# A change to a kernel

A Trainium2 kernel in raw Bass. Each change is traced through the code before it is run; then its result is given, and at the end why.

## The inputs

From the reference program:

~~~python
kernel_name = 'mk_vit_tower_d1_tok_img256_r4_06f017'
~~~

The reference program's inputs, by name, type and shape:

~~~text
x: float32 [32, 3, 64, 64]
L0_tok_W: float32 [64, 768]
L0_tok_b: float32 [64]
L0_attn_ln_g: float32 [64]
L0_attn_ln_b: float32 [64]
L0_attn_w_qkv: float32 [64, 768]
L0_attn_w_out: float32 [256, 64]
L0_attn_b_out: float32 [64]
L0_attn_res_kernel: float32 [8, 1, 33, 1]
L0_ffn_Wg: float32 [64, 8]
L0_ffn_bg: float32 [8]
L0_ffn_W1: float32 [8, 64, 128]
L0_ffn_b1: float32 [8, 128]
L0_ffn_W2: float32 [8, 128, 64]
L0_ffn_b2: float32 [8, 64]
~~~

## The kernel

This version passes the check below. Parts that the changes do not touch are left out, as marked.

~~~python
from contextlib import ExitStack
import numpy as np
import concourse.bass as bass
from concourse import mybir
F32 = mybir.dt.float32
BF16 = mybir.dt.bfloat16
F16 = mybir.dt.float16
ALU = mybir.AluOpType
ACT = mybir.ActivationFunctionType
AX = mybir.AxisListType.X
IMAGES = 32
TOKENS = 16
PADS = 112
ROWS = TOKENS + 1
PER_TILE = 7
TILES = -(-IMAGES // PER_TILE)
D = 64
HEADS = 8
DH = 32
CHUNKS = 6
EXPERTS = 8
HIDDEN = 128
ITERS = 6
EPS = 1e-5
BLOCKS = [min(PER_TILE, IMAGES - PER_TILE * t) for t in range(TILES)]
R = [ROWS * n for n in BLOCKS]
OFF = [ROWS * PER_TILE * t for t in range(TILES)]
RMAX = R[0]
ALL_ROWS = ROWS * IMAGES
C = HEADS * ROWS
WIDE = 128
S = 256.0
FAR = float(2.0 ** 100)
# ... lines 34 to 36 left out
CST = dict(ident=128, blocks=RMAX, wcol=ROWS, wsym=ROWS, eye=ROWS, selw=PER_TILE,
           before=EXPERTS * EXPERTS, farl=RMAX, farr=RMAX)
def starts(widths):
    out, at = {}, 0
    for name, w in widths.items():
        out[name] = (at, at + w)
        at += w
    return out, at
def vit_layer(nc, x_in, p128_in, p65_in, p119_in, b2_in, cst_in, out):
    with ExitStack() as ctx:
        def sb(name, shape, dt=F32):
            return ctx.enter_context(nc.sbuf_tensor(name, shape, dt))
        def sem(name):
            return ctx.enter_context(nc.semaphore(name))
# ... lines 51 to 60 left out
        def v128(name):
            return p128[:, col128[name][0]:col128[name][1]]
        def v65(name, rows=D):
            return p65[0:rows, col65[name][0]:col65[name][1]]
        def v119(name):
            return p119[:, col119[name][0]:col119[name][1]]
        def const(name, rows=128):
            return cst[0:rows, colc[name][0]:colc[name][1]]
# ... lines 69 to 96 left out
        score = sb("score", [RMAX, 2, HEADS, ROWS])
        smax = sb("smax", [RMAX, 2, HEADS])
        e = sb("e", [RMAX, 2, HEADS, ROWS])
        z = sb("z", [RMAX, 2, HEADS])
        rz = sb("rz", [RMAX, 2, HEADS])
        a = sb("a", [RMAX, TILES, HEADS, ROWS])
        peaks = sb("peaks", [RMAX, 2, TILES])
        colw = sb("colw", [PER_TILE, TILES, HEADS, ROWS])
        peak = sb("peak", [RMAX, 2])
        peak2 = sb("peak2", [2, 1])
        peakd = sb("peakd", [2, 2])
        scale = sb("scale", [RMAX, 1])
        rscale = sb("rscale", [RMAX, 1])
        ones2 = sb("ones2", [2, RMAX])
        bd = sb("bd", [RMAX, TILES, 2, HEADS, WIDE], F16)
        qbd = sb("qbd", [RMAX, TILES, 2, HEADS, WIDE], F16)
        aT = sb("aT", [RMAX, TILES, 2, HEADS, WIDE], F16)
        a16 = sb("a16", [RMAX, TILES, 2, HEADS, ROWS], F16)
        x16 = sb("x16", [RMAX, TILES, 2, HEADS, ROWS], F16)
        q16 = sb("q16", [RMAX, TILES, 2, HEADS, ROWS], F16)
        times = sb("times", [128, 3, 128], F16)
        blocks16 = sb("blocks16", [RMAX, RMAX], F16)
        ident16 = sb("ident16", [128, 128], F16)
        v3 = sb("v3", [RMAX, TILES, 3, HEADS * D], BF16)
        vrest = sb("vrest", [RMAX, 2, HEADS * D])
        toepbd = sb("toepbd", [RMAX, HEADS, RMAX])
        xm = sb("xm", [RMAX, TILES, HEADS, ROWS])
        yv3 = sb("yv3", [RMAX, 2, 3, HEADS * D], BF16)
        yvrest = sb("yvrest", [RMAX, 2, HEADS * D])
        farl = sb("farl", [128, RMAX], BF16)
        farr = sb("farr", [128, 4, RMAX], BF16)
        zn = sb("zn", [RMAX, TILES, D])
        zT = sb("zT", [128, TILES, RMAX])
        gate = sb("gate", [RMAX, EXPERTS])
        ahead = sb("ahead", [RMAX, 2, EXPERTS, EXPERTS])
        rank = sb("rank", [RMAX, EXPERTS])
        pick = sb("pick", [RMAX, TILES, EXPERTS])
        pickT = sb("pickT", [128, 2, RMAX])
        pickTb = sb("pickTb", [128, 2, RMAX], BF16)
        onehot = sb("onehot", [128, EXPERTS, HIDDEN], BF16)
        hid = sb("hid", [HIDDEN, 2, EXPERTS, RMAX])
        hidm = sb("hidm", [HIDDEN, 2, EXPERTS, RMAX])
        ps = ctx.enter_context(nc.psum_tensor("ps", [128, 8, 512], F32))
        def bank(b, rows, cols):
            return ps[0:rows, b, 0:cols]
        B_EMB, B_K, B_V = 0, 1, 2
        B_COLS, AT_COLS = 0, D
        B_SCORE = 3
        B_XT, B_GRAM, B_Q, AT_Q = 5, 5, 5, 256
        B_AT = 6
        B_WVO, B_PEAK, B_TOEP, B_IDLE = 3, 0, 1, 7
        def B_ITER(t): return 2 + t
        def B_YV(t): return t % 2
        def B_FFN(t): return t % 2
        B_ATT, B_MISC, B_UP, B_PICK = 2, 3, 4, 6
        x_in_sem = [sem(f"x_loaded{t}") for t in range(TILES)]
# ... lines 153 to 159 left out
            "score_done", "cols_done", "gram_done", "at_done"))
        toep_done, peakT_done, peakb_done = sem("toep_done"), sem("peakT_done"), sem("peakb_done")
        q_made, x_made = sem("q_made"), sem("x_made")
        yv_done, att_done, zt_done, gate_done = (sem(n) for n in ("yv_done", "att_done", "zt_done", "gate_done"))
        up_done, pickT_done, pickb_done, ffn_done = (sem(n) for n in (
            "up_done", "pickT_done", "pickb_done", "ffn_done"))
        dve_step = sem("dve_step")
        conv_read, base_complete = sem("conv_read"), sem("base_complete")
        setup_done, choose_step = sem("setup_done"), sem("choose_step")
        emb_read, arg_ready, xc_ready = sem("emb_read"), sem("arg_ready"), sem("xc_ready")
        k_ready, score_ready, score_read = sem("k_ready"), sem("score_ready"), sem("score_read")
        a_ready, abd_ready = sem("a_ready"), sem("abd_ready")
        peak_ready, peakd_ready = sem("peak_ready"), sem("peakd_ready")
        ah_ready = sem("ah_ready")
        abd_act_ready = sem("abd_act_ready")
        al_ready = sem("al_ready")
        xh_ready, xl_ready, xbd_ready, xbd_act_ready = (sem(n) for n in (
            "xh_ready", "xl_ready", "xbd_ready", "xbd_act_ready"))
        qh_ready, ql_ready, qbd_ready, qbd_act_ready = (sem(n) for n in (
            "qh_ready", "ql_ready", "qbd_ready", "qbd_act_ready"))
        scale_ready = sem("scale_ready")
        v_cut, v_cut_step = sem("v_cut"), sem("v_cut_step")
        yv1_ready, yvrest_ready, yv2_ready, yv3_ready = (sem(n) for n in (
            "yv1_ready", "yvrest_ready", "yv2_ready", "yv3_ready"))
        h2_read, arg2_ready, zn_ready = sem("h2_read"), sem("arg2_ready"), sem("zn_ready")
        gate_read, pick_ready, pickT_ready, hidm_ready, res_ready = (sem(n) for n in (
            "gate_read", "pick_ready", "pickT_ready", "hidm_ready", "res_ready"))
        wvo_ready, xnT_ready, qk_ready, v_ready, e_ready = (sem(n) for n in (
            "wvo_ready", "xnT_ready", "qk_ready", "v_ready", "e_ready"))
        cols_ready, gram_read, at_ready = sem("cols_ready"), sem("gram_read"), sem("at_ready")
        zT_ready, hid_ready = sem("zT_ready"), sem("hid_ready")
        pool_setup, rstd_ready, rstd2_ready, base_ready, base_step = (sem(n) for n in (
            "pool_setup", "rstd_ready", "rstd2_ready", "base_ready", "base_step"))
        def x_tile(t, c):
            at = CHUNKS * OFF[t] + c * R[t]
            return x_sb[:, at:at + R[t]]
        def blocks(t, ap):
            return ap[:, :, None, :].broadcast_to([R[t], ap.shape[1], BLOCKS[t], ROWS])
        def mask(t, heads=HEADS):
            m = const("blocks", R[t])[:, 0:R[t]].rearrange("p (g c) -> p g c", c=ROWS)
            return m[:, None, :, :].broadcast_to([R[t], heads, BLOCKS[t], ROWS])
        def spread(engine_tt, dst, src, t, n):
            r = slice(0, R[t])
            shape = [R[t], 2 * HEADS, n, ROWS]
            m = blocks16[r, 0:n * ROWS].rearrange("p (g c) -> p g c", c=ROWS)
            return engine_tt(
                dst[r, t, :, :, 0:n * ROWS].rearrange("p s h (g c) -> p (s h) g c", c=ROWS),
                src[r, t].rearrange("p s h c -> p (s h) c")[:, :, None, :].broadcast_to(shape),
                m[:, None, :, :].broadcast_to(shape), ALU.mult)
        def by_image(ap):
            return ap.rearrange("p h (g c) -> p h g c", c=ROWS)
        ACT_BLOCKS = [2] * (TILES - 1) + [1]
        block = ctx.enter_context(nc.Block())
        fills = [("exponent", exponent[:], -0.5), ("xnT", xnT[:], 0.0), ("p65", p65[D:, :], 0.0),
                 ("wvo", wvo[D:, :], 0.0), ("kT", kT[:], 0.0),
                 ("peaks", peaks[:], 0.0), ("ones2", ones2[:], S ** -0.5), ("zero", zero[:], 0.0),
                 ("bd", bd[:, 0:TILES - 1, :, :, RMAX:], 0.0), ("bd", bd[:, TILES - 1, :, :, R[-1]:], 0.0),
                 ("b2", b2[:], 0.0), ("pickT", pickT[:], 0.0), ("pickTb", pickTb[:], 0.0),
                 ("aT", aT[:, 0:TILES - 1, :, :, RMAX:], 0.0), ("aT", aT[:, TILES - 1, :, :, R[-1]:], 0.0),
                 ("zT", zT[D:, :, :], 0.0), ("zT", zT[D:D + 1, :, :], 1.0),
                 ("v", v[64:RMAX, TILES - 1, :], 0.0), ("base", base[64:RMAX, TILES - 1, :], 0.0),
                 ("qbd", qbd[:, 0:TILES - 1, :, :, RMAX:], 0.0), ("qbd", qbd[:, TILES - 1, :, :, R[-1]:], 0.0)]
        def filled(name):
            return max(n + 1 for n, fill in enumerate(fills) if fill[0] == name)
        @block.sync
        def _(sp):
            sp.dma_start(p128[:, 0:CHUNKS * D], p128_in[:, 0:CHUNKS * D]).then_inc(tokw_loaded, 16)
            for t in range(TILES):
                cols = slice(CHUNKS * OFF[t], CHUNKS * (OFF[t] + R[t]))
                sp.dma_start(x_sb[:, cols], x_in[:, cols]).then_inc(x_in_sem[t], 16)
            sp.dma_start(p119[:, D:], p119_in[:, D:]).then_inc(p119_loaded, 16)
# ... lines 231 to 242 left out
        def _(pool):
            def fill(n):
                if n:
                    pool.wait_ge(pool_setup, n)
                nc.gpsimd.memset(fills[n][1], fills[n][2]).then_inc(pool_setup, 1)
            def rstd_of(t):
                r = slice(0, R[t])
                pool.wait_ge(arg_ready, 2 * (t + 1))
                nc.gpsimd.tensor_tensor(rstd[r, t, :], powarg[r, t, :], exponent[r, :],
                                        ALU.pow).then_inc(rstd_ready, 1)
# ... lines 253 to 255 left out
            def base_of(t):
                r = slice(0, R[t])
                if t == 0:
                    pool.wait_ge(p119_loaded, 16)
                pool.wait_ge(xc_ready, 2 * (t + 1))
                nc.gpsimd.tensor_tensor(base[r, t, :], h[r, t, :], v119("bout")[r, :],
                                        ALU.add).then_inc(base_step, 1)
                pool.wait_ge(base_step, t + 1)
                nc.gpsimd.tensor_tensor(base[r, t, :], base[r, t, :], h2[r, t, :],
                                        ALU.add).then_inc(base_ready, 1)
            def cut_v(t):
                r = slice(0, R[t])
                no_v = zero[r, 0:1].broadcast_to([R[t], HEADS * D])
                pool.wait_ge(v_ready, t + 1)
                nc.gpsimd.tensor_tensor(v3[r, t, 0], v[r, t], no_v, ALU.add).then_inc(v_cut_step, 1)
                pool.wait_ge(v_cut_step, 3 * t + 1)
                nc.gpsimd.tensor_tensor(vrest[r, t % 2], v[r, t], v3[r, t, 0], ALU.subtract).then_inc(v_cut_step, 1)
                pool.wait_ge(v_cut_step, 3 * t + 2)
                nc.gpsimd.tensor_tensor(v3[r, t, 1], vrest[r, t % 2], no_v, ALU.add).then_inc(v_cut_step, 1)
                pool.wait_ge(v_cut_step, 3 * t + 3)
                nc.gpsimd.tensor_tensor(v3[r, t, 2], vrest[r, t % 2], v3[r, t, 1], ALU.subtract).then_inc(v_cut, 1)
            pool.wait_ge(pool_setup, group_ends[0])
            rstd_of(0)
# ... lines 279 to 290 left out
            pool.wait_ge(base_ready, TILES)
            nc.gpsimd.tensor_tensor(base[:, :, :], base[:, :, :], conv[:, :, :], ALU.add).then_inc(base_complete, 1)
            def third_yv(t):
                r, p = slice(0, R[t]), t % 2
                pool.wait_ge(yv2_ready, t + 1)
                nc.gpsimd.tensor_tensor(yv3[r, p, 2], yvrest[r, p], yv3[r, p, 1], ALU.subtract
                                        ).then_inc(yv3_ready, 1)
# ... lines 298 to 307 left out
        def _(act):
# ... lines 309 to 317 left out
            def turned(t):
                if t == 0:
                    act.wait_ge(p65_loaded, 16)
                    act.wait_ge(pool_setup, filled("xnT"))
                act.wait_ge(xt_done, t + 1)
                cols = slice(OFF[t], OFF[t] + R[t])
                nc.scalar.activation(
                    xnT[0:D, cols].rearrange("p (n s) -> p n s", s=ROWS)[:, :, 1:ROWS],
                    bank(B_XT, D, R[t]).rearrange("p (n s) -> p n s", s=ROWS)[:, :, 1:ROWS],
                    ACT.Identity, bias=ln[:, 1:2], scale=ln[:, 0:1]).then_inc(xnT_ready, 1)
            def q_k_out(t):
                p = t % 2
# ... lines 330 to 340 left out
                nc.scalar.activation(qT[:, p, :, 0:R[t]],
                                     ps[:, B_Q, AT_Q:AT_Q + 2 * R[t]].rearrange("p (c n) -> p c n", c=2),
                                     ACT.Copy, scale=DH ** -0.5).then_inc(qk_ready, 1)
            def v_out(t):
                r = slice(0, R[t])
                if t == TILES - 1:
                    act.wait_ge(pool_setup, filled("v"))
                act.wait_ge(v_done, t + 1)
                nc.scalar.copy(v[r, t, :], bank(B_V, R[t], HEADS * D)).then_inc(v_ready, 1)
            def softmax_exp(t):
                act.wait_ge(score_ready, t + 1)
                nc.scalar.activation(e[0:R[t], t % 2], score[0:R[t], t % 2], ACT.Exp).then_inc(e_ready, 1)
            def spread_last(dst, src, t):
                r = slice(0, R[t])
                for g in range(BLOCKS[t] - ACT_BLOCKS[t], BLOCKS[t]):
                    last = nc.scalar.activation(
                        dst[r, t, :, :, ROWS * g:ROWS * g + ROWS].rearrange("p s h c -> p (s h) c"),
                        src[r, t].rearrange("p s h c -> p (s h) c"), ACT.Copy,
                        scale=const("blocks", R[t])[:, ROWS * g:ROWS * g + 1])
                return last
            def spread_a(t):
                if t == 0:
                    act.wait_ge(cst_loaded, 16)
                act.wait_ge(al_ready, t + 1)
                spread_last(bd, a16, t).then_inc(abd_act_ready, 1)
            def columns_out(t):
                act.wait_ge(cols_done, t + 1)
                nc.scalar.copy(colw[0:BLOCKS[t], t], ps[0:BLOCKS[t], B_COLS, AT_COLS:AT_COLS + C].rearrange(
                    "p (h c) -> p h c", c=ROWS)).then_inc(cols_ready, 1)
            def gram_out(t):
                act.wait_ge(gram_done, t + 1)
                nc.scalar.copy(xm[0:R[t], t], bank(B_GRAM, R[t], C).rearrange(
                    "p (h c) -> p h c", c=ROWS)).then_inc(gram_read, 1)
            def turned_a(t, part):
                if t == 0 and part == 0:
                    act.wait_ge(pool_setup, filled("aT"))
                act.wait_ge(at_done, 2 * t + part + 1)
                nc.scalar.copy(aT[0:R[t], t, part, :, 0:R[t]],
                               ps[0:R[t], B_AT + part, :].bitcast(F16).rearrange("p (h n) -> p h n", h=HEADS)[:, :, 0:R[t]]
                               ).then_inc(at_ready, 1)
            act.wait_ge(pool_setup, filled("wvo"))
# ... lines 382 to 385 left out
                    turned(s)
                if s >= 2:
                    spread_a(s - 2)
                if 1 <= s <= TILES:
                    softmax_exp(s - 1)
                if s >= 2:
                    columns_out(s - 2)
                    gram_out(s - 2)
                    turned_a(s - 2, 0)
                if s < TILES:
                    q_k_out(s)
                if s >= 2:
                    turned_a(s - 2, 1)
                if s < TILES:
                    v_out(s)
            def start_x(t):
                r = slice(0, R[t])
                nc.scalar.activation(x16[r, t, 0], xm[r, t], ACT.Copy, scale=rscale[r, 0:1]).then_inc(xh_ready, 1)
            def first_x(t, count):
                r = slice(0, R[t])
                act.wait_ge(x_made, count)
                nc.scalar.activation(x16[r, t, 0], ps[r, B_ITER(t), C:2 * C].rearrange("p (h c) -> p h c", c=ROWS),
                                     ACT.Copy, scale=-0.25 / S).then_inc(xh_ready, 1)
            def spread_x(t, count):
                act.wait_ge(xl_ready, count)
                spread_last(bd, x16, t).then_inc(xbd_act_ready, 1)
            def first_q(t, count):
                r = slice(0, R[t])
                act.wait_ge(q_made, count)
                nc.scalar.activation(q16[r, t, 0], ps[r, B_ITER(t), 0:C].rearrange("p (h c) -> p h c", c=ROWS),
                                     ACT.Copy, scale=1.0 / S).then_inc(qh_ready, 1)
            def spread_q(t, count):
                act.wait_ge(ql_ready, count)
                spread_last(qbd, q16, t).then_inc(qbd_act_ready, 1)
            act.wait_ge(scale_ready, 1)
            for t in range(TILES):
                start_x(t)
                if t >= 1:
                    spread_x(t - 1, t)
            act.wait_ge(toep_done, 1)
            nc.scalar.copy(conv[:, :, :], bank(B_TOEP, RMAX, TILES * D).rearrange("p (t d) -> p t d", t=TILES)
                           ).then_inc(conv_read, 1)
            with act.Fori(0, ITERS) as it:
                for t in range(TILES):
                    first_q(t, it * TILES + (t + 1))
                    if t == 0:
                        spread_x(TILES - 1, it * TILES + TILES)
                    else:
                        spread_q(t - 1, it * TILES + t)
                for t in range(TILES):
                    first_x(t, it * TILES + (t + 1))
                    if t == 0:
                        spread_q(TILES - 1, it * TILES + TILES)
                    else:
                        spread_x(t - 1, it * TILES + (TILES + t))
            def first_yv(t):
                act.wait_ge(yv_done, t + 1)
                if t >= 2:
                    act.wait_ge(att_done, t - 1)
                nc.scalar.activation(yv3[0:R[t], t % 2, 0], bank(B_YV(t), R[t], HEADS * D), ACT.Copy,
                                     scale=1.0 / S).then_inc(yv1_ready, 1)
            def second_yv(t):
                act.wait_ge(yvrest_ready, t + 1)
                nc.scalar.copy(yv3[0:R[t], t % 2, 1], yvrest[0:R[t], t % 2]).then_inc(yv2_ready, 1)
            def gelu(t, half):
                act.wait_ge(up_done, 2 * t + half + 1)
                if t >= 2 and half == 0:
                    act.wait_ge(hidm_ready, 2 * (t - 1))
                nc.scalar.activation(hid[:, t % 2, 4 * half:4 * half + 4, 0:R[t]],
                                     bank(B_UP + half, HIDDEN, 4 * R[t]).rearrange("p (e n) -> p e n", e=4),
                                     ACT.Gelu).then_inc(hid_ready, 1)
            def pick_out(t):
                p = t % 2
                act.wait_ge(pickT_done, t + 1)
                if t >= 2:
                    act.wait_ge(ffn_done, t - 1)
                src = bank(B_MISC, EXPERTS, R[t])
                nc.scalar.copy(pickTb[0:EXPERTS, p, 0:R[t]], src).then_inc(pickT_ready, 1)
                nc.scalar.copy(pickT[0:EXPERTS, p, 0:R[t]], src).then_inc(pickT_ready, 1)
            def z_out(t):
                act.wait_ge(zt_done, t + 1)
                nc.scalar.copy(zT[0:D, t, 0:R[t]], bank(B_MISC, D, R[t])).then_inc(zT_ready, 1)
# ... lines 468 to 485 left out
        def _(dve):
            steps = [0]
            def own(instruction):
                steps[0] += 1
                instruction.then_inc(dve_step, 1)
                dve.wait_ge(dve_step, steps[0])
            tt, ts, stt = nc.vector.tensor_tensor, nc.vector.tensor_scalar, nc.vector.scalar_tensor_tensor
            def layernorm_stats(t, src):
                r = slice(0, R[t])
                own(nc.vector.bn_stats(stats[r, t, :], src))
                own(nc.vector.bn_aggr(moments[r, t, :], stats[r, t, :]))
            def masks():
                dve.wait_ge(cst_loaded, 16)
                nc.vector.tensor_copy(farl[:, :], const("farl")).then_inc(setup_done, 1)
                nc.vector.tensor_copy(farr[:, :, :], const("farr")[:, None, :].broadcast_to([128, 4, RMAX])
                                      ).then_inc(setup_done, 1)
                nc.vector.tensor_copy(blocks16[:, :], const("blocks", RMAX)).then_inc(setup_done, 1)
                nc.vector.tensor_copy(ident16[:, :], ident).then_inc(setup_done, 1)
            def other_constants():
                nc.vector.tensor_copy(onehot[:, :, :],
                                      ident[:, 0:EXPERTS][:, :, None].broadcast_to([128, EXPERTS, HIDDEN])).then_inc(setup_done, 1)
                dve.wait_ge(p119_loaded, 16)
                tt(by_image(toepbd[:, :, :]), blocks(0, toep), mask(0), ALU.mult).then_inc(setup_done, 1)
                for n, factor in enumerate((-3.5 * S, 2.75 * S, -3.375 * S)):
                    ts(times[:, n, :], ident, factor, None, ALU.mult).then_inc(setup_done, 1)
            def embed(t):
                r = slice(0, R[t])
                if t == 0:
                    dve.wait_ge(tokb_loaded, 16)
                dve.wait_ge(emb_done, t + 1)
                tt(h[r, t, :], bank(B_EMB, R[t], D), v119("tokb")[r, :], ALU.add).then_inc(emb_read, 1)
                dve.wait_ge(emb_read, t + 1)
                layernorm_stats(t, h[r, t, :])
                ts(powarg[r, t, 0:1], moments[r, t, 1:2], EPS, None, ALU.add).then_inc(arg_ready, 1)
                ts(powarg[r, t, 1:2], moments[r, t, 1:2], 1.0 + EPS, EPS * EPS, ALU.mult, ALU.add
                   ).then_inc(arg_ready, 1)
            def normalise(t):
                r = slice(0, R[t])
                dve.wait_ge(rstd_ready, t + 1)
                ts(xc[r, t, :], h[r, t, :], moments[r, t, 0:1], rstd[r, t, 1:2], ALU.subtract, ALU.mult
                   ).then_inc(xc_ready, 1)
                ts(h2[r, t, :], h[r, t, :], moments[r, t, 0:1], rstd[r, t, 0:1], ALU.subtract, ALU.mult
                   ).then_inc(xc_ready, 1)
            def scores_out(t):
# ... lines 530 to 541 left out
                tt(score[r, p], score[r, p], smax[r, p, :, None].broadcast_to([R[t], HEADS, ROWS]),
                   ALU.subtract).then_inc(score_ready, 1)
            def softmax(t):
                r = slice(0, R[t])
# ... lines 546 to 552 left out
                own(tt(e[r, p], e[r, p], rz[r, p, :, None].broadcast_to([R[t], HEADS, ROWS]), ALU.mult))
                tt(a[r, t], e[r, p], wsym, ALU.mult).then_inc(a_ready, 1)
                own(nc.vector.tensor_reduce(z[r, p, :], e[r, p], AX, ALU.add))
                dve.wait_ge(a_ready, 2 * t + 1)
                nc.vector.tensor_copy(a16[r, t, 0], a[r, t]).then_inc(ah_ready, 1)
                nc.vector.tensor_reduce(peaks[r, 0, t:t + 1], z[r, p, :], AX, ALU.max).then_inc(a_ready, 1)
            def spread_a(t):
                r = slice(0, R[t])
                if t == 0:
                    dve.wait_ge(setup_done, 4)
                dve.wait_ge(ah_ready, t + 1)
                tt(a16[r, t, 1], a[r, t], a16[r, t, 0], ALU.subtract).then_inc(al_ready, 1)
                dve.wait_ge(al_ready, t + 1)
                spread(tt, bd, a16, t, BLOCKS[t] - ACT_BLOCKS[t]).then_inc(abd_ready, 1)
            def column_peaks(tiles, rows):
                n = len(tiles)
                t0 = tiles[0]
                pads = colw[0:rows, t0:t0 + n, :, 0:1].rearrange("p t h c -> p (t h) c")
                own(ts(pads, pads, PADS ** -0.5, None, ALU.mult))
                own(nc.vector.tensor_reduce(peaks[0:rows, 1, t0:t0 + n],
                                            colw[0:rows, t0:t0 + n].rearrange("p t h c -> p t (h c)"),
                                            AX, ALU.max))
# ... lines 575 to 588 left out
                if 1 <= s <= TILES:
                    if s == 1:
                        dve.wait_ge(pool_setup, filled("peaks"))
                    softmax(s - 1)
            dve.wait_ge(cols_ready, TILES - 1)
            dve.wait_ge(a_ready, 2 * TILES)
            column_peaks(range(TILES - 1), PER_TILE)
            dve.wait_ge(cols_ready, TILES)
            column_peaks([TILES - 1], BLOCKS[-1])
            nc.vector.tensor_reduce(peak[:, :], peaks[:, :, :], AX, ALU.max).then_inc(peak_ready, 1)
            dve.wait_ge(peakT_done, 1)
            own(nc.vector.tensor_reduce(peak2[:, :], bank(B_PEAK, 2, RMAX), AX, ALU.max))
            ts(peakd[:, :], ident[0:2, 0:2], peak2[:, 0:1], None, ALU.mult).then_inc(peakd_ready, 1)
            dve.wait_ge(peakb_done, 1)
            own(nc.vector.tensor_reduce(scale[:, :], bank(B_PEAK, RMAX, 2), AX, ALU.mult))
            nc.vector.reciprocal(rscale[:, :], scale[:, :]).then_inc(scale_ready, 1)
            def start_x(t):
                r = slice(0, R[t])
                dve.wait_ge(xh_ready, t + 1)
                stt(x16[r, t, 1], xm[r, t], rscale[r, 0:1], x16[r, t, 0], ALU.mult, ALU.subtract
                    ).then_inc(xl_ready, 1)
            def second_x(t, count):
                r = slice(0, R[t])
                dve.wait_ge(xh_ready, count)
                stt(x16[r, t, 1], ps[r, B_ITER(t), C:2 * C].rearrange("p (h c) -> p h c", c=ROWS), -0.25 / S,
                    x16[r, t, 0], ALU.mult, ALU.subtract).then_inc(xl_ready, 1)
            def spread_x(t, count):
                dve.wait_ge(xl_ready, count)
                spread(tt, bd, x16, t, BLOCKS[t] - ACT_BLOCKS[t]).then_inc(xbd_ready, 1)
            def second_q(t, count):
                r = slice(0, R[t])
                dve.wait_ge(qh_ready, count)
                stt(q16[r, t, 1], ps[r, B_ITER(t), 0:C].rearrange("p (h c) -> p h c", c=ROWS), 1.0 / S,
                    q16[r, t, 0], ALU.mult, ALU.subtract).then_inc(ql_ready, 1)
            def spread_q(t, count):
                dve.wait_ge(ql_ready, count)
                spread(tt, qbd, q16, t, BLOCKS[t] - ACT_BLOCKS[t]).then_inc(qbd_ready, 1)
            dve.wait_ge(scale_ready, 1)
            dve.wait_ge(gram_read, TILES)
            dve.wait_ge(at_done, 2 * TILES)
            for t in range(TILES):
                start_x(t)
                if t >= 1:
                    spread_x(t - 1, t)
            with dve.Fori(0, ITERS) as it:
                for t in range(TILES):
                    second_q(t, it * TILES + (t + 1))
                    if t == 0:
                        spread_x(TILES - 1, it * TILES + TILES)
                    else:
                        spread_q(t - 1, it * TILES + t)
                for t in range(TILES):
                    second_x(t, it * TILES + (TILES + t + 1))
                    if t == 0:
                        spread_q(TILES - 1, it * TILES + TILES)
                    else:
                        spread_x(t - 1, it * TILES + (TILES + t))
            def rest_of_yv(t):
                r = slice(0, R[t])
                p = t % 2
                dve.wait_ge(yv1_ready, t + 1)
                if t >= 2:
                    dve.wait_ge(yv3_ready, t - 1)
                stt(yvrest[r, p], bank(B_YV(t), R[t], HEADS * D), 1.0 / S, yv3[r, p, 0], ALU.mult, ALU.subtract
                    ).then_inc(yvrest_ready, 1)
            def attention_out(t):
                r = slice(0, R[t])
                dve.wait_ge(att_done, t + 1)
                nc.vector.tensor_reduce(att[r], bank(B_ATT, R[t], 3 * D).rearrange("p (j d) -> p d j", j=3),
                                        AX, ALU.add).then_inc(h2_read, 1)
                dve.wait_ge(h2_read, t + 1)
                if t == 0:
                    dve.wait_ge(base_complete, 1)
                own(tt(h2[r, t, :], base[r, t, :], att[r], ALU.add))
                layernorm_stats(t, h2[r, t, :])
                ts(powarg[r, t, 0:1], moments[r, t, 1:2], EPS, None, ALU.add).then_inc(arg2_ready, 1)
            def normalise_h2(t):
                r = slice(0, R[t])
                dve.wait_ge(rstd2_ready, t + 1)
                ts(zn[r, t, :], h2[r, t, :], moments[r, t, 0:1], rstd[r, t, 0:1], ALU.subtract, ALU.mult
                   ).then_inc(zn_ready, 1)
            def choose(t):
# ... lines 671 to 679 left out
                own(tt(tied, other, mine, ALU.is_equal))
                own(tt(tied, tied, const("before", R[t]).rearrange("p (e j) -> p e j", e=EXPERTS), ALU.mult))
                dve.wait_ge(choose_step, t + 1)
                own(nc.vector.tensor_reduce(rank[r, :], ahead[r].rearrange("p k e j -> p e k j"),
                                            mybir.AxisListType.XY, ALU.add))
                ts(pick[r, t, :], rank[r, :], 2.0, None, ALU.is_lt).then_inc(pick_ready, 1)
            def pick_hidden(t, half):
                p = t % 2
                dve.wait_ge(pickb_done, 2 * t + half + 1)
                dve.wait_ge(hid_ready, 2 * t + half + 1)
                if t >= 2:
                    dve.wait_ge(ffn_done, t - 1)
                tt(hidm[:, p, 4 * half:4 * half + 4, 0:R[t]], hid[:, p, 4 * half:4 * half + 4, 0:R[t]],
                   bank(B_PICK + half, HIDDEN, 4 * R[t]).rearrange("p (e n) -> p e n", e=4), ALU.mult
                   ).then_inc(hidm_ready, 1)
            def result(t):
                r = slice(0, R[t])
                dve.wait_ge(ffn_done, t + 1)
                tt(res[r, t, :], h2[r, t, :], bank(B_FFN(t), R[t], D), ALU.add).then_inc(res_ready, 1)
            rest_of_yv(0)
            spread_x(TILES - 1, (ITERS + 1) * TILES)
            r = slice(0, R[0])
            dve.wait_ge(yv2_ready, 1)
            tt(yv3[r, 0, 2], yvrest[r, 0], yv3[r, 0, 1], ALU.subtract).then_inc(yv3_ready, 1)
            rest_of_yv(1)
            for s in range(1, TILES + 2):
# ... lines 706 to 718 left out
        def _(pe):
            mm = nc.tensor.matmul
            def parts_product(out, stationary, moving):
                steps = [(stationary[:, i], moving[:, j]) for i in range(stationary.shape[1])
                         for j in range(moving.shape[1])]
                for i, (lhsT, rhs) in enumerate(steps):
                    last = mm(out, lhsT, rhs, start=(i == 0), stop=(i == len(steps) - 1))
                return last
            def w_v_w_out():
                pe.wait_ge(wv_loaded, 16)
                for c in range(2):
                    last = mm(ps[0:D, B_WVO, c * 4 * D:(c + 1) * 4 * D], wvT[:, c, :], woutbd[:, c, :],
                              start=True, stop=True)
                last.then_inc(wvo_done, 1)
            def embed(t):
                pe.wait_ge(x_in_sem[t], 16)
                if t == 0:
                    pe.wait_ge(tokw_loaded, 16)
                if t >= 1:
                    pe.wait_ge(emb_read, t)
                if t >= 4:
                    pe.wait_ge(cols_ready, t - 3)
                for c in range(CHUNKS):
                    last = mm(bank(B_EMB, R[t], D), x_tile(t, c), tokw[:, c, :],
                              start=(c == 0), stop=(c == CHUNKS - 1))
                last.then_inc(emb_done, 1)
            def turn(t):
                pe.wait_ge(xc_ready, 2 * t + 1)
                if t == 0:
                    pe.wait_ge(cst_loaded, 16)
                if t >= 1:
                    pe.wait_ge(qk_ready, 5 * t)
                nc.tensor.transpose(bank(B_XT, D, R[t]), xc[0:R[t], t, :], ident[0:R[t], 0:R[t]]
                                    ).then_inc(xt_done, 1)
            def project(t):
# ... lines 754 to 760 left out
                for c in range(2):
                    last = mm(ps[:, B_K, c * R[t]:(c + 1) * R[t]], wqk[:, 2 + c, :], cols, start=True, stop=True)
                last.then_inc(k_done, 1)
                if t >= 2:
                    pe.wait_ge(gram_read, t - 1)
                for c in range(2):
                    at = AT_Q + c * R[t]
                    last = mm(ps[:, B_Q, at:at + R[t]], wqk[:, c, :], cols, start=True, stop=True)
                last.then_inc(q_done, 1)
                if t == 0:
                    pe.wait_ge(wvo_ready, 1)
                if t >= 1:
                    pe.wait_ge(v_ready, t)
                mm(bank(B_V, R[t], HEADS * D), cols, wvo[:, :], start=True, stop=True).then_inc(v_done, 1)
            def scores(t):
                p = t % 2
# ... lines 777 to 779 left out
                for c in range(2):
# ... lines 781 to 785 left out
                    mm(out.rearrange("p (h n) -> p h n", h=4), qT[:, p, c, 0:R[t]], kT[:, p, c, :, 0:R[t]],
                       start=False, stop=True).then_inc(score_done, 1)
            def gram(t):
                r = slice(0, R[t])
# ... lines 790 to 793 left out
                mm(ps[0:BLOCKS[t], B_COLS, AT_COLS:AT_COLS + C], const("selw", R[t])[:, 0:BLOCKS[t]],
                   a[r, t].rearrange("p h c -> p (h c)"), start=True, stop=True).then_inc(cols_done, 1)
                if t == 0:
                    pe.wait_ge(pool_setup, filled("bd"))
                if t >= 1:
                    pe.wait_ge(gram_read, t)
# ... lines 800 to 803 left out
                for k in range(HEADS):
                    last = parts_product(ps[:, B_GRAM, k * ROWS:(k + 1) * ROWS], bd[r, t, :, k],
                                         a16[r, t, :, k])
                last.then_inc(gram_done, 1)
            def turn_a(t):
                r = slice(0, R[t])
                for part in range(2):
                    if t >= 1:
                        pe.wait_ge(at_ready, 2 * (t - 1) + part + 1)
                    out16 = ps[:, B_AT + part, :].bitcast(F16).rearrange("p (h n) -> p h n", h=HEADS)
                    for k in range(HEADS):
                        last = nc.tensor.transpose(out16[:, k, 0:R[t]], bd[r, t, part, k, :], ident16[r, r])
                    last.then_inc(at_done, 1)
            def convolution(heads):
                for k in heads:
                    last = mm(bank(B_TOEP, RMAX, TILES * D).rearrange("p (t d) -> p t d", t=TILES),
                              toepbd[:, k, :], v[:, :, k * D:(k + 1) * D], start=(k == 0), stop=(k == HEADS - 1))
                return last
            def keep_clock_up(n):
                for _ in range(n):
                    mm(bank(B_IDLE, 128, 512), xnT[:, 0:128], xnT[:, 0:512], start=True, stop=True)
            pe.wait_ge(pool_setup, filled("xnT"))
            keep_clock_up(2)
# ... lines 827 to 836 left out
                if 1 <= s <= TILES:
                    scores(s - 1)
                if s == TILES + 1:
                    pe.wait_ge(setup_done, 6)
                    pe.wait_ge(v_ready, TILES)
                    pe.wait_ge(qk_ready, 5 * TILES)
                    convolution(range(3))
                if s >= 2:
                    gram(s - 2)
                    turn_a(s - 2)
                if s < TILES:
                    project(s)
            pe.wait_ge(peak_ready, 1)
            nc.tensor.transpose(bank(B_PEAK, 2, RMAX), peak[:, :], ident[0:RMAX, 0:RMAX]
                                ).then_inc(peakT_done, 1)
            pe.wait_ge(peakd_ready, 1)
            mm(bank(B_PEAK, RMAX, 2), ones2[:, :], peakd[:, :], start=True, stop=True).then_inc(peakb_done, 1)
            convolution(range(3, HEADS)).then_inc(toep_done, 1)
            pe.wait_ge(at_ready, 2 * TILES)
            pe.wait_ge(pool_setup, filled("qbd"))
            pe.wait_ge(setup_done, 9)
            def times_unit(t, at, n, parts, start):
                r = slice(0, R[t])
                for i in range(2):
                    mm(ps[:, B_ITER(t), at:at + C], times[r, n, :], parts[r, t, i].rearrange("p h c -> p (h c)"),
                       start=(start and i == 0), stop=False)
            def add_square(t, at, spread_parts, parts):
                r = slice(0, R[t])
                for k in range(HEADS):
                    for i in range(2):
                        for j in range(2):
                            last = mm(ps[:, B_ITER(t), at + k * ROWS:at + (k + 1) * ROWS], spread_parts[r, t, i, k, :],
                                      parts[r, t, j, k, :], start=False, stop=(k == HEADS - 1 and i + j == 2))
                return last
            with pe.Fori(0, ITERS) as it:
                for t in range(TILES):
                    pe.wait_ge(xl_ready, it * TILES + (t + 1))
                    times_unit(t, 0, 0, x16, True)
                    pe.wait_ge(xbd_ready, it * TILES + (t + 1))
                    pe.wait_ge(xbd_act_ready, it * TILES + (t + 1))
                    add_square(t, 0, bd, x16).then_inc(q_made, 1)
                for t in range(TILES):
                    pe.wait_ge(ql_ready, it * TILES + (t + 1))
                    times_unit(t, C, 2, x16, True)
                    times_unit(t, C, 1, q16, False)
                    pe.wait_ge(qbd_ready, it * TILES + (t + 1))
                    pe.wait_ge(qbd_act_ready, it * TILES + (t + 1))
                    add_square(t, C, qbd, q16).then_inc(x_made, 1)
            def x_times_v(t):
                r = slice(0, R[t])
                pe.wait_ge(xbd_ready, TILES * ITERS + t + 1)
                pe.wait_ge(xbd_act_ready, TILES * ITERS + t + 1)
                pe.wait_ge(v_cut, t + 1)
                if t >= 2:
                    pe.wait_ge(yvrest_ready, t - 1)
                if t == 1:
                    pe.wait_ge(conv_read, 1)
                if t >= 4:
                    pe.wait_ge(res_ready, t - 3)
                for k in range(HEADS):
                    last = parts_product(ps[:, B_YV(t), k * D:(k + 1) * D], bd[r, t, :, k],
                                         v3[r, t, :, k * D:(k + 1) * D])
                last.then_inc(yv_done, 1)
            def a_times(t):
                r = slice(0, R[t])
                pe.wait_ge(yv3_ready, t + 1)
                if t >= 1:
                    pe.wait_ge(h2_read, t)
                steps = [(k, i) for k in range(HEADS) for i in range(2)]
                for n, (k, i) in enumerate(steps):
                    last = mm(bank(B_ATT, 128, 3 * D).rearrange("p (j d) -> p j d", j=3), aT[r, t, i, k],
                              yv3[r, t % 2, :, k * D:(k + 1) * D], start=(n == 0), stop=(n == len(steps) - 1))
                last.then_inc(att_done, 1)
            def turn_z(t):
                pe.wait_ge(zn_ready, t + 1)
                if t >= 1:
                    pe.wait_ge(pickT_ready, 2 * t)
                nc.tensor.transpose(bank(B_MISC, D, R[t]), zn[0:R[t], t, :], ident[0:R[t], 0:R[t]]
                                    ).then_inc(zt_done, 1)
            def gates(t):
                if t == 0:
                    pe.wait_ge(bias_loaded, 32)
                    pe.wait_ge(ffn_loaded, 32)
                    pe.wait_ge(pool_setup, filled("zT"))
                pe.wait_ge(zT_ready, t + 1)
                mm(bank(B_MISC, R[t], EXPERTS), zT[:, t, 0:R[t]], wg, start=True, stop=True
                   ).then_inc(gate_done, 1)
            def up(t, half):
                if t >= 1:
                    pe.wait_ge(hid_ready, 2 * (t - 1) + half + 1)
                for k in range(4):
                    last = mm(ps[:, B_UP + half, k * R[t]:(k + 1) * R[t]], w1[:, 4 * half + k, :],
                              zT[:, t, 0:R[t]], start=True, stop=True)
                last.then_inc(up_done, 1)
            def turn_picks(t):
                pe.wait_ge(pick_ready, t + 1)
                nc.tensor.transpose(bank(B_MISC, EXPERTS, R[t]), pick[0:R[t], t, :], ident[0:R[t], 0:R[t]]
                                    ).then_inc(pickT_done, 1)
            def picks(t):
                pe.wait_ge(pickT_ready, 2 * t + 1)
                for half in range(2):
                    if t >= 1:
                        pe.wait_ge(hidm_ready, 2 * (t - 1) + half + 1)
                    for k in range(4):
                        last = mm(ps[:, B_PICK + half, k * R[t]:(k + 1) * R[t]], onehot[:, 4 * half + k, :],
                                  pickTb[:, t % 2, 0:R[t]], start=True, stop=True)
                    last.then_inc(pickb_done, 1)
            def down(t):
                out = bank(B_FFN(t), R[t], D)
                pe.wait_ge(yvrest_ready, min(t + 3, TILES))
                pe.wait_ge(pickT_ready, 2 * t + 2)
                mm(out, pickT[:, t % 2, 0:R[t]], b2[:, :], start=True, stop=False)
                for k in range(EXPERTS):
                    if k % 4 == 0:
                        pe.wait_ge(hidm_ready, 2 * t + k // 4 + 1)
                    last = mm(out, hidm[:, t % 2, k, 0:R[t]], w2[:, k, :], start=False, stop=(k == EXPERTS - 1))
                last.then_inc(ffn_done, 1)
            def yv_step(t):
                return max(1, t - 2) if t < 4 else t - 1
            x_times_v(0)
            x_times_v(1)
            for s in range(1, TILES + 2):
                if s >= 2:
                    gates(s - 2)
                if s == 1:
                    pe.wait_ge(xl_ready, (ITERS + 1) * TILES)
                if s <= TILES:
                    a_times(s - 1)
# ... lines 965 to 976 left out
def shape_constants():
# ... lines 978 to 981 left out
    parts = {}
# ... lines 983 to 1001 left out
    return out
def pack(rows, widths, parts):
    cols, n = starts(widths)
    out = np.zeros((rows, n), np.float32)
    for name, (lo, hi) in cols.items():
        out[:len(parts[name]), lo:hi] = parts[name]
    return out
def kernel(x, L0_tok_W, L0_tok_b, L0_attn_ln_g, L0_attn_ln_b, L0_attn_w_qkv, L0_attn_w_out, L0_attn_b_out,
# ... lines 1010 to 1043 left out
    args = [nc.dram_tensor(f"{n}_dram", a.shape, F32, kind="ExternalInput").ap() for n, a in arrays.items()]
    out = nc.dram_tensor("out_dram", [ALL_ROWS, D], F32, kind="ExternalOutput").ap()
# ... lines 1046 to 1050 left out
~~~

## The check

Each version is built for the chip and then run in the instruction-level simulator with its race detector on. The run must end, and the outputs must be finite and agree with the reference within bounds. A version can fail by a data race, a semaphore race, a deadlock, NaN or inf, wrong values, a read of memory that it has not written, or a refusal by the build. The simulator fills memory that was never written with NaN and refuses most reads of bytes that still belong to an earlier tile.

## Change 1, to the kernel above

~~~diff
--- before.py
+++ after.py
@@ -115,6 +115,7 @@
         x16 = sb("x16", [RMAX, TILES, 2, HEADS, ROWS], F16)
         q16 = sb("q16", [RMAX, TILES, 2, HEADS, ROWS], F16)
         times = sb("times", [128, 3, 128], F16)
+        rest = sb("rest", [RMAX, HEADS, ROWS])
         blocks16 = sb("blocks16", [RMAX, RMAX], F16)
         ident16 = sb("ident16", [128, 128], F16)
         v3 = sb("v3", [RMAX, TILES, 3, HEADS * D], BF16)
@@ -178,6 +179,7 @@
         qh_ready, ql_ready, qbd_ready, qbd_act_ready = (sem(n) for n in (
             "qh_ready", "ql_ready", "qbd_ready", "qbd_act_ready"))
         scale_ready = sem("scale_ready")
+        rest_ready = sem("rest_ready")
         v_cut, v_cut_step = sem("v_cut"), sem("v_cut_step")
         yv1_ready, yvrest_ready, yv2_ready, yv3_ready = (sem(n) for n in (
             "yv1_ready", "yvrest_ready", "yv2_ready", "yv3_ready"))
@@ -206,6 +208,8 @@
                 dst[r, t, :, :, 0:n * ROWS].rearrange("p s h (g c) -> p (s h) g c", c=ROWS),
                 src[r, t].rearrange("p s h c -> p (s h) c")[:, :, None, :].broadcast_to(shape),
                 m[:, None, :, :].broadcast_to(shape), ALU.mult)
+        def product(t, part):
+            return ps[0:R[t], B_ITER(t), 0:2 * C].rearrange("p (h s c) -> p h s c", h=HEADS, s=2)[:, :, part, :]
         def by_image(ap):
             return ap.rearrange("p h (g c) -> p h g c", c=ROWS)
         ACT_BLOCKS = [2] * (TILES - 1) + [1]
@@ -404,16 +408,14 @@
             def first_x(t, count):
                 r = slice(0, R[t])
                 act.wait_ge(x_made, count)
-                nc.scalar.activation(x16[r, t, 0], ps[r, B_ITER(t), C:2 * C].rearrange("p (h c) -> p h c", c=ROWS),
-                                     ACT.Copy, scale=-0.25 / S).then_inc(xh_ready, 1)
+                nc.scalar.activation(x16[r, t, 0], product(t, 0), ACT.Copy, scale=-0.25 / S).then_inc(xh_ready, 1)
             def spread_x(t, count):
                 act.wait_ge(xl_ready, count)
                 spread_last(bd, x16, t).then_inc(xbd_act_ready, 1)
             def first_q(t, count):
                 r = slice(0, R[t])
                 act.wait_ge(q_made, count)
-                nc.scalar.activation(q16[r, t, 0], ps[r, B_ITER(t), 0:C].rearrange("p (h c) -> p h c", c=ROWS),
-                                     ACT.Copy, scale=1.0 / S).then_inc(qh_ready, 1)
+                nc.scalar.activation(q16[r, t, 0], product(t, 0), ACT.Copy, scale=1.0 / S).then_inc(qh_ready, 1)
             def spread_q(t, count):
                 act.wait_ge(ql_ready, count)
                 spread_last(qbd, q16, t).then_inc(qbd_act_ready, 1)
@@ -607,19 +609,21 @@
                 dve.wait_ge(xh_ready, t + 1)
                 stt(x16[r, t, 1], xm[r, t], rscale[r, 0:1], x16[r, t, 0], ALU.mult, ALU.subtract
                     ).then_inc(xl_ready, 1)
-            def second_x(t, count):
+            def second_x(t, count, step):
                 r = slice(0, R[t])
                 dve.wait_ge(xh_ready, count)
-                stt(x16[r, t, 1], ps[r, B_ITER(t), C:2 * C].rearrange("p (h c) -> p h c", c=ROWS), -0.25 / S,
-                    x16[r, t, 0], ALU.mult, ALU.subtract).then_inc(xl_ready, 1)
+                stt(rest[r], product(t, 0), -0.25 / S, x16[r, t, 0], ALU.mult, ALU.subtract).then_inc(rest_ready, 1)
+                dve.wait_ge(rest_ready, step)
+                stt(x16[r, t, 1], product(t, 1), -0.25 / S, rest[r], ALU.mult, ALU.add).then_inc(xl_ready, 1)
             def spread_x(t, count):
                 dve.wait_ge(xl_ready, count)
                 spread(tt, bd, x16, t, BLOCKS[t] - ACT_BLOCKS[t]).then_inc(xbd_ready, 1)
-            def second_q(t, count):
+            def second_q(t, count, step):
                 r = slice(0, R[t])
                 dve.wait_ge(qh_ready, count)
-                stt(q16[r, t, 1], ps[r, B_ITER(t), 0:C].rearrange("p (h c) -> p h c", c=ROWS), 1.0 / S,
-                    q16[r, t, 0], ALU.mult, ALU.subtract).then_inc(ql_ready, 1)
+                stt(rest[r], product(t, 0), 1.0 / S, q16[r, t, 0], ALU.mult, ALU.subtract).then_inc(rest_ready, 1)
+                dve.wait_ge(rest_ready, step)
+                stt(q16[r, t, 1], product(t, 1), 1.0 / S, rest[r], ALU.mult, ALU.add).then_inc(ql_ready, 1)
             def spread_q(t, count):
                 dve.wait_ge(ql_ready, count)
                 spread(tt, qbd, q16, t, BLOCKS[t] - ACT_BLOCKS[t]).then_inc(qbd_ready, 1)
@@ -632,13 +636,13 @@
                     spread_x(t - 1, t)
             with dve.Fori(0, ITERS) as it:
                 for t in range(TILES):
-                    second_q(t, it * TILES + (t + 1))
+                    second_q(t, it * TILES + (t + 1), it * (2 * TILES) + (t + 1))
                     if t == 0:
                         spread_x(TILES - 1, it * TILES + TILES)
                     else:
                         spread_q(t - 1, it * TILES + t)
                 for t in range(TILES):
-                    second_x(t, it * TILES + (TILES + t + 1))
+                    second_x(t, it * TILES + (TILES + t + 1), it * (2 * TILES) + (TILES + t + 1))
                     if t == 0:
                         spread_q(TILES - 1, it * TILES + TILES)
                     else:
@@ -855,33 +859,32 @@
             pe.wait_ge(at_ready, 2 * TILES)
             pe.wait_ge(pool_setup, filled("qbd"))
             pe.wait_ge(setup_done, 9)
-            def times_unit(t, at, n, parts, start):
-                r = slice(0, R[t])
-                for i in range(2):
-                    mm(ps[:, B_ITER(t), at:at + C], times[r, n, :], parts[r, t, i].rearrange("p h c -> p (h c)"),
-                       start=(start and i == 0), stop=False)
-            def add_square(t, at, spread_parts, parts):
+            def times_unit(t, n, parts, start):
+                r = slice(0, R[t])
+                mm(ps[:, B_ITER(t), 0:2 * C].rearrange("p (h s c) -> p h s c", h=HEADS, s=2), times[r, n, :],
+                   parts[r, t].rearrange("p s h c -> p h s c"), start=start, stop=False)
+            def add_square(t, spread_parts, parts):
                 r = slice(0, R[t])
                 for k in range(HEADS):
+                    both = ps[:, B_ITER(t), 2 * k * ROWS:2 * (k + 1) * ROWS].rearrange("p (s c) -> p s c", s=2)
                     for i in range(2):
-                        for j in range(2):
-                            last = mm(ps[:, B_ITER(t), at + k * ROWS:at + (k + 1) * ROWS], spread_parts[r, t, i, k, :],
-                                      parts[r, t, j, k, :], start=False, stop=(k == HEADS - 1 and i + j == 2))
+                        last = mm(both, spread_parts[r, t, i, k, :], parts[r, t, :, k, :],
+                                  start=False, stop=(k == HEADS - 1 and i == 1))
                 return last
             with pe.Fori(0, ITERS) as it:
                 for t in range(TILES):
                     pe.wait_ge(xl_ready, it * TILES + (t + 1))
-                    times_unit(t, 0, 0, x16, True)
+                    times_unit(t, 0, x16, True)
                     pe.wait_ge(xbd_ready, it * TILES + (t + 1))
                     pe.wait_ge(xbd_act_ready, it * TILES + (t + 1))
-                    add_square(t, 0, bd, x16).then_inc(q_made, 1)
+                    add_square(t, bd, x16).then_inc(q_made, 1)
                 for t in range(TILES):
                     pe.wait_ge(ql_ready, it * TILES + (t + 1))
-                    times_unit(t, C, 2, x16, True)
-                    times_unit(t, C, 1, q16, False)
+                    times_unit(t, 2, x16, True)
+                    times_unit(t, 1, q16, False)
                     pe.wait_ge(qbd_ready, it * TILES + (t + 1))
                     pe.wait_ge(qbd_act_ready, it * TILES + (t + 1))
-                    add_square(t, C, qbd, q16).then_inc(x_made, 1)
+                    add_square(t, qbd, q16).then_inc(x_made, 1)
             def x_times_v(t):
                 r = slice(0, R[t])
                 pe.wait_ge(xbd_ready, TILES * ITERS + t + 1)
~~~

### Trace

1. The hunks, in order:
   - New SBUF tensor `rest`, [119, 8, 17] fp32.
   - New semaphore `rest_ready`.
   - New view `product(t, part)` of bank 2+t, columns 0:272, as (h s c).
   - ACT `first_x` and `first_q` read `product(t, 0)`.
   - DVE `second_x` and `second_q` become two `stt` instructions through `rest`, with a new argument `step`.
   - The DVE loop passes `step`.
   - PE `times_unit` and `add_square` lose `at`, and write both parts side by side. Q and X now share columns 0:272, where Q had 0:136 and X had 136:272.

2. Constants: TILES = 5, R = 119 four times and then 68, C = 8 × 17 = 136. The span 2C = 272 fp32 is 1088 bytes, inside one 2 KiB bank. `rest` grows a partition by 8 × 17 × 4 = 544 bytes, which is small.

3. Shapes. In `times_unit` the output is [128, 8, 2, 17], with steps 34, 17, 1. The moving operand `parts[r, t]`, turned to `p h s c`, is [R, 8, 2, 17], with steps 17, 136, 1. The orders agree: element (h, s, c) lands at 34h + 17s + c. In `add_square` head k covers columns 34k to 34k+33, viewed as [2, 17], against `parts[r, t, :, k, :]`, also [2, 17]. For k = 7 the span is 238:272. `product(t, 1)` picks 34h + 17 + c, the same map. There are three free dimensions, 272 moving columns (under 512), and both operands remain fp16 in SBUF from partition 0. The `stt` operands are one PSUM tensor and one SBUF tensor, all [R, 8, 17], which respects the limit of one PSUM input for VectorE.

4. Accumulation bits. Q: one matmul with `start=True` covers all 272 columns and 128 partitions, so it clears the bank and sets every column. The 16 matmuls of `add_square`, `start=False`, then add. X: `times_unit(t, 2, x16, True)` clears and overwrites; `times_unit(t, 1, q16, False)` and the squares add. The Trainium skill's PSUM page says a `first_mm` clears the whole bank's bits, which does harm only if another group in that bank is still open. Q's group is finished when X's begins, so no partial sum is lost.

5. Does X overwrite Q before its readers finish? This is the new overlap. For it = 0, t = 0, PE waits `ql_ready` ≥ 1. That increment sits on the second `stt`, which reads `product(t, 1)`. The first `stt` reads `product(t, 0)` and is complete by `dve.wait_ge(rest_ready, step)`. ACT's read is complete by `dve.wait_ge(qh_ready, count)` before either. All three reads precede the increment. For it = 3, t = 2 the wait is 18, which is 15 earlier plus the third of this trip; for it = 5, t = 4 it is 30, the last one. Closed for Q.

6. Does the next Q overwrite X too soon? PE waits `xl_ready` ≥ 5·it + t + 1. `start_x` supplies 5. At it = 1, t = 0 the wait is 6, met only by `second_x(0)` of trip 0, whose two `stt` follow `xh_ready` ≥ 6. At it = 5, t = 4 the wait is 30, which is `second_x(4)` of trip 4. This reuse is ordered as well.

7. The first Q now also writes columns 136:272, previously touched only in X.
   - Bank 2: V was read by `v_out`, and PE waits `v_ready` TILES.
   - Banks 3 and 4: scores were read by DVE before it reached `start_x`, whose `xl_ready` PE waits for. The lines of `scores_out` are partly left out.
   - Bank 5: `qk_ready` 25 and DVE's `gram_read` TILES.
   - Bank 6: `at_ready` 10 on PE.
   
   After the loop, banks 2 to 6 are reused behind `xl_ready` 35 or results derived from it.

8. Counts of `rest_ready`. Only DVE increments it, once per `second_*`, so ten per trip. In trip 0, Q waits 1 to 5 and X waits 6 to 10. In trip 3, Q waits 31 to 35. The last wait is 50 + 5 + 4 + 1 = 60. Each wait equals the number issued so far, so a wait is met exactly by the `stt` before it. The Vector page warns that a same-engine read after write needs such a wait; it is present.

9. `rest` is one buffer for all tiles: can `second_q(1)` overwrite it while `second_q(0)`'s second `stt` still reads? Between them DVE runs `spread_x(4)`. No semaphore wait names that reader: `spread_q(t-1)` waits only for the preceding tile, and ACT's `first_q(t+1)` is likewise one behind. The order rests on DVE itself. The Trainium skill's VectorE page says the next op does not start until the pipe empties, but adds that a next op that is not held starts earlier, so it is not a general fence. The tensor engine page gives VectorE a strict FIFO queue. Here the writer is two instructions after the reader; a whole wide `spread` lies between. For the new write to land first it would have to pass `spread` and the reader in that FIFO. This is a write after read, not the stale read the page measures. It is the access left least guarded, and a detector that demands a semaphore for it would object.

10. Reads before writes: `rest[r]` is fully written over R rows by the first `stt` before the second reads the same rows. Tile 4 uses 68 rows in both. No NaN source appears.

11. Arithmetic. The old code formed P = P0 + P1, stored fp16(P/S), then the remainder. The new code stores hi = fp16(P0/S), `rest` = P0/S − hi, lo = P1/S + `rest`. Then hi + lo = (P0 + P1)/S, apart from lo's rounding. The X case uses −0.25/S in all three places, so the sign is consistent, and the second op changes properly to `ALU.add`.

12. Does the low part lose accuracy, since P1 no longer feeds hi? Each trip carries lo through the same left operator as hi. For small modes x' ≈ 0.25 · 13 · x, from 3.5, 2.75 and 3.375, so lo may grow about 3.25 times a trip. Its fp16 rounding grows with it; an early rounding in the old form was amplified by those same later trips. The error should be a small multiple of the old one rather than a new order of magnitude. The bound of the check is unstated, so a slight risk remains.

13. Bank conflicts within a tile: ACT reads, then DVE after `qh_ready` or `xh_ready`, then PE after `ql_ready` or `xl_ready`. Different tiles sit in different banks, 2 to 6. No cycle of waits is added, as the only new wait is on DVE's own preceding instruction.

14. Forecast: the version should pass. The riskiest new access is PE's X product over Q's columns; `pe.wait_ge(ql_ready, it * TILES + (t + 1))` closes it. The residual doubts are the single `rest` buffer, guarded by DVE queue order, and some loss of accuracy in lo.

Verdict before the run: it passes the check (chance of passing: 80 in 100).

### Result

The version failed with a data race.

~~~text
RaceCondition: Single-core race (core 0)
WRITE(rest) without proper synchronization with prior op READ(rest) which is DVE instruction #134, but this WRITE is only synchronized with DVE instructions through #133.
Prior Instruction I-799 : DVE TensorScalarPtr wait:S[rest_ready]>=R[DVE_tmp_796] out=[dt.float16@q16_set+136:[[1360, 119], [1, 136]]] in=[dt.float32@ps_set+1041:[[4096, 119], [34, 8], [1, 17]], 0.00390625, dt.float32@rest_set:[[136, 119], [1, 136]]] op0=AluOpType.mult reverse0=False op1=AluOpType.add reverse1=False apply_transpose=False is_tensor_scalar_addr=False is_scalar_tensor_tensor=True is_tensor_tensor_scan=False negate_second_output=False  update:S[ql_ready]++1
Current Instruction I-807 : DVE TensorScalarPtr wait:S[qh_ready]>=R[DVE_tmp_804] out=[dt.float32@rest_set:[[136, 119], [1, 136]]] in=[dt.float32@ps_set+1536:[[4096, 119], [34, 8], [1, 17]], 0.00390625, dt.float16@q16_set+272:[[1360, 119], [1, 136]]] op0=AluOpType.mult reverse0=False op1=AluOpType.subtract reverse1=False apply_transpose=False is_tensor_scalar_addr=False is_scalar_tensor_tensor=True is_tensor_tensor_scan=False negate_second_output=False  update:S[rest_ready]++1
~~~

## Trying a fix

Step 9 found it: #134, the second `stt` of one `second_q`, still reads `rest` when the next one's first `stt` writes it, with DVE synchronized only through #133. Its `ql_ready` must be waited for first; `second_x` needs the same with `xl_ready`.

~~~diff
--- before.py
+++ after.py
@@ -616,4 +616,5 @@
                 dve.wait_ge(rest_ready, step)
                 stt(x16[r, t, 1], product(t, 1), -0.25 / S, rest[r], ALU.mult, ALU.add).then_inc(xl_ready, 1)
+                dve.wait_ge(xl_ready, count)
             def spread_x(t, count):
                 dve.wait_ge(xl_ready, count)
@@ -625,4 +626,5 @@
                 dve.wait_ge(rest_ready, step)
                 stt(q16[r, t, 1], product(t, 1), 1.0 / S, rest[r], ALU.mult, ALU.add).then_inc(ql_ready, 1)
+                dve.wait_ge(ql_ready, count)
             def spread_q(t, count):
                 dve.wait_ge(ql_ready, count)
~~~

Each reader's own increment brings its semaphore exactly to `count`: `ql_ready` to 5·it + t + 1, `xl_ready` to 5·it + 5 + t + 1, the five from `start_x` included. So no wait can deadlock, and every next write of `rest`, across phases and trips too, follows the read. The remaining risks are the accuracy of the low parts and a race in left-out lines that the first fault hid; both look small. Chance of passing: 84 in 100.

The patched version passed the check.

The run confirms that the two waits together satisfy the check; neither was tested alone, and the patched version was not run on a chip. The patch cures the fault and keeps the change. "still reads" overstates the message, which shows only missing order. Inside the loop each `spread` now also waits for the second `stt` just before it; a wait just ahead of the next first `stt`, not run, would order the two accesses of `rest` without that.

## Why change 1 failed

The rule comes from the message: between two DVE instructions, too, a write needs a completed wait or an explicit drain covering the earlier read. Before the change these two functions shared no scratch: one `stt` wrote straight into `x16[r, t, 1]` or `q16[r, t, 1]`, indexed by tile.

On a chip, likely only the checker objects (not run): the Trainium skill's tensor-engine page calls DVE strict FIFO, and a whole `spread` separates the two. Its Vector page measures stale reads after writes, not this write after read.

The trace in hindsight. Step 9 left the pair that it had found to queue order: "The order rests on DVE itself." It noted that a detector demanding a semaphore "would object" and called this the access left least guarded. Step 14 went wrong: it demoted the pair to a residual doubt, named PE's X product the riskiest new access and forecast a pass. The kernel's `own` helper, which waits on `dve_step` after each increment, and the new `rest_ready` wait both showed DVE ordered against itself by semaphore.

Step 9's "No semaphore wait names that reader" is true of the interval between the two calls. `spread_q(0)` waits for exactly that `ql_ready` value, but the loop issues it after `second_q(1)`, so in the failing version the wait comes one call late.

The recounted sums in steps 5, 6 and 8 hold. The accuracy doubt of step 12 applies equally to the patched version, which keeps that arithmetic and stays within the check's bounds.

To carry over. When a change adds one scratch buffer shared by successive tiles or trips on VectorE, find the wait that covers its last reader and confirm that it is issued before the next write. For this race detector, queue order on VectorE does not stand in for that wait.
